# A change to a kernel

A Trainium2 kernel in raw Bass. Each change is traced through the code before it is run; then its result is given, and at the end why.

## The inputs

From the reference program:

~~~python
kernel_name = 'mk_sandwich_d1_jaxref_r4_f5bb2b'
~~~

The reference program's inputs, by name, type and shape:

~~~text
L0_attn_x: float32 [8, 512, 256]
L0_attn_Wqk_t: float32 [256, 256]
L0_attn_Wv_t: float32 [256, 256]
L0_attn_Wo_t: float32 [256, 256]
L0_attn_tau_t: float32 [16, 1, 1]
L0_attn_Wqk_c: float32 [256, 256]
L0_attn_Wv_c: float32 [256, 256]
L0_attn_Wo_c: float32 [256, 256]
L0_attn_tau_c: float32 [8, 1, 1]
L0_attn_ln1_w: float32 [256]
L0_attn_ln1_b: float32 [256]
L0_attn_ln2_w: float32 [256]
L0_attn_ln2_b: float32 [256]
L0_attn_gamma1: float32 [256]
L0_attn_gamma2: float32 [256]
L0_ffn_w_router: float32 [256, 8]
L0_ffn_w1: float32 [8, 256, 1024]
L0_ffn_b1: float32 [8, 1024]
L0_ffn_w2: float32 [8, 1024, 256]
L0_ffn_b2: float32 [8, 256]
~~~

## The kernel

This version passes the check below. Parts that the changes do not touch are left out, as marked.

~~~python
import collections
import math
import struct
from contextlib import ExitStack
import numpy as np
import concourse.bass as bass
from concourse import mybir
B, N, D = 8, 512, 256
H, DH = 16, 16
CH, CDH = 8, 32
NE, HID = 8, 1024
EPS = 1e-5
P = 128
C = N // P
KC = D // P
# ... lines 16 to 20 left out
SINGLES = SUBTILES - 2 * PAIRS
NUNITS = PAIRS + SINGLES
BEGUN = -(-(2 * N * (B - 2) - NE * (2 * SUB - 1)) // (2 * SUB))
LEFT_PAIRS = PAIRS - BEGUN
LEFT = SUBTILES - 2 * BEGUN
# ... lines 26 to 35 left out
PRE_USES, POST_USES, LATE_USES = 7, 18, 4
BEHIND = 3
# ... lines 38 to 40 left out
CONST = {}
# ... lines 42 to 50 left out
VEC = {}
_at = 0
for _name, _width in [("gamma1", D), ("gamma2", D), ("tau_t", H), ("tau_c", 2), ("ln1_w", KC), ("ln1_b", KC),
                      ("ln2_w", KC), ("ln2_b", KC), ("router", KC * NE)]:
    VEC[_name] = (_at, _width)
# ... lines 56 to 73 stand in the diff
    def body(b, par, att=True, early=False, pre=False, post=False, late=False, first=False):
# ... lines 75 to 82 stand in the diff
            if att:
                do["att_end"](b, par, pos, first)
    body(-2, 0, att=False, early=True)
    body(-1, 1, att=False, early=True, pre=True)
    body(0, 0, early=True, pre=True, first=True)
    body(1, 1, early=True, pre=True, post=True)
    with eng.Fori(0, B // 2 - 2) as lap:
        b = 2 * lap + 2
        body(b, 0, early=True, pre=True, post=True, late=True)
        body(b + 1, 1, early=True, pre=True, post=True, late=True)
    body(B - 2, 0, pre=True, post=True, late=True)
    body(B - 1, 1, post=True, late=True)
    for name in ("unit0", "drain0", "unit1", "drain1"):
        do[name](B - 1, 1)
def tail(own):
    do = dict.fromkeys(STEPS, lambda *_: None)
    do.update(own)
    def at_slot(k):
        for name, b in TAIL_AT.get(k, []):
            do[name](b, b % 2)
    return at_slot
def at_least(eng, sem, value):
    if not isinstance(value, int) or value > 0:
        eng.wait_ge(sem, value)
def wait_alone(eng, sem, value, spare):
    eng.wait_ge(sem, value)
    eng.sem_inc(spare, 1)
class Chain:
    def __init__(self, eng, sem, per):
        self.eng, self.sem, self.per, self.n, self.b = eng, sem, per, 0, 0
    def did(self, ins):
        ins.then_inc(self.sem, 1)
        self.n += 1
    def at(self, b):
        assert self.n in (0, self.per), (self.n, self.per)
        self.b, self.n = b, 0
    def wait(self, spare=None):
        self.eng.wait_ge(self.sem, self.b * self.per + self.n)
        if spare is not None:
            self.eng.sem_inc(spare, 1)
def program(nc, x, weights, vecs, consts, experts1, experts2, out):
    f32, bf16, i32, u32 = mybir.dt.float32, mybir.dt.bfloat16, mybir.dt.int32, mybir.dt.uint32
    ACT, ALU, AX = mybir.ActivationFunctionType, mybir.AluOpType, mybir.AxisListType
    ds = bass.ds
# ... lines 127 to 132 left out
    with outer:
# ... lines 134 to 137 left out
        sb, _, sem = make(outer)
        alone = sem("alone")
        X = sb("X", [P, B * C, D], f32)
        KT = sb("KT", [P, NCONST], f32)
        COUNT = sb("COUNT", [P, C + 1, NE], f32)
        RI = sb("RI", [P, SUBTILES, HALVES], i32)
        WI = sb("WI", [P, NUNITS], i32)
        OK = sb("OK", [P, SUBTILES, HALVES], f32)
        DUMP = sb("DUMP", [P, SUBTILES, HALVES], f32)
        FE = sb("FE", [P, SUBTILES], f32)
# ... lines 148 to 150 left out
        def stats(v, chain, src, st, mv, var, signal):
            v.sem_inc(alone, 1)
            for c in range(C):
                chain.did(v.bn_stats(st[:, c, :], src(c)))
            chain.wait(alone)
            for c in range(C):
                chain.did(v.bn_aggr(mv[:, c, :], st[:, c, :]))
            chain.wait()
            v.tensor_scalar_add(var, mv[:, :, 1], EPS).then_inc(signal, 1)
        STATS = 2 * C
        sb, pb, sem = make(outer)
        WB = sb("WB", [P, 4, KC, D], f32)
        VV = sb("VV", [P, NVEC], f32)
        RS = sb("RS", [P, B * C], f32)
        OT = sb("OT", [P, GROUPS, N], f32)
        ON = sb("ON", [P, C, D], f32)
# ... lines 167 to 173 stand in the diff
        GS = sb("GS", [P, 2, P], f32)
        DG = sb("DG", [P, 2, P], f32)
        L = sb("L", [P, 2, CDH], f32)
# ... lines 177 to 193 left out
        HALF = sb("HALF", [P, 2, C], f32)
# ... lines 195 to 202 left out
        mix = ExitStack()
        sb, pb, _ = make(mix)
# ... lines 205 to 230 left out
        pre_links, post_links = sem("pre_links"), sem("post_links")
        z1_ready, rs_ready = sem("z1_ready"), sem("rs_ready")
        qf_ready, sq_ready, qp_ready, np_ready = sem("qf_ready"), sem("sq_ready"), sem("qp_ready"), sem("np_ready")
# ... lines 234 to 239 stand in the diff
        s_full, e_ready, pv_done, po_read = sem("s_full"), sem("e_ready"), sem("pv_done"), sem("po_read")
        on_ready, otn_ready, z2_ready, x2t_ready = sem("on_ready"), sem("otn_ready"), sem("z2_ready"), sem("x2t_ready")
        qc_ready, dg_ready, l_ready, lx_ready, at_ready = (sem("qc_ready"), sem("dg_ready"), sem("l_ready"),
                                                          sem("lx_ready"), sem("at_ready"))
        mb_ready, we_ready, z3_ready, z3t_ready = sem("mb_ready"), sem("we_ready"), sem("z3_ready"), sem("z3t_ready")
        lg_ready, pr_ready, oh_ready, slot_ready = sem("lg_ready"), sem("pr_ready"), sem("oh_ready"), sem("slot_ready")
# ... lines 246 to 257 stand in the diff
        def operand(tile, g):
            first = g % 2 * 4
            return tile[:, g // 2, :].rearrange("p (h n) -> p h n", h=H // KC)[:, first:first + 4]
        def load_keys(eng, g):
            a, first = operand(OPA, g), g % 2 * 4
            v = qs[g // 2].rearrange("k d h n -> (k d) h n")[:, first:first + 4]
            for at, parts in ((0, 3), (3, 2), (5, 1)):
                eng.dma_start(a[DH * at:DH * (at + parts)], v[0:DH * parts]).then_inc(op_loaded[g], 16)
            eng.dma_start(a[6 * DH:6 * DH + 3], ns[:, 4 * g:4 * g + 4, :]).then_inc(op_loaded[g], 16)
        def load_queries(eng, g):
            o, first = operand(OPB, g), g % 2 * 4
# ... lines 269 to 279 stand in the diff
            if isinstance(b, int) and b == 0 and j in (1, 2):
                return PB[:, j - 1, :]
            return PA[:, :]
        def sync_program(sp):
            xv = x.rearrange("(b p c) e -> b p c e", p=P, c=C)
            sp.dma_start(X[:, 0:C, :], xv[0]).then_inc(x_loaded, 16)
# ... lines 286 to 290 left out
            for b in range(1, B):
                sp.dma_start(X[:, C * b:C * b + C, :], xv[b]).then_inc(x_rest, 16)
            sp.wait_ge(setup_pool, 6)
            def store(b, m):
                wait_alone(sp, qp_ready, KC * b + m + 1, alone)
                for g in (2 * m, 2 * m + 1):
                    at_least(sp, op_loaded[g], LOADS * b)
                for k in range(3):
                    sp.dma_start(qs[m][k].rearrange("d h n -> h d n"), QP[:, m, k, :]).then_inc(q_written, 16)
            def store_norms(b):
                at_least(sp, np_ready, b + 1)
                sp.dma_start(ns.rearrange("x h n -> h x n"), NP[:, :, :]).then_inc(q_written, 16)
            def load(b, m):
                wait_alone(sp, q_written, STORES * (b + 1), alone)
                at_least(sp, s_full, UNITS * b - UNITS // 2 * (1 - m))
# ... lines 306 to 309 left out
            def clear(b):
                sp.dma_start(rows.rearrange("(e b p r) f -> b p e (r f)", e=NE, b=B, p=P)[ds(b, 1)]
# ... lines 312 to 319 left out
            def sq(b, par):
# ... lines 321 to 324 left out
            do["sq"] = sq
            return do
        def gpsimd_program(pool):
            g = nc.gpsimd
            two_ones = struct.unpack("<f", struct.pack("<I", 0x3F803F80))[0]
            pool.sem_inc(rows_free, 1)
            g.memset(HALF[:, :, :], -0.5).then_inc(half_ready, 1)
# ... lines 332 to 344 left out
            def qk(m):
                def step(b, par):
                    pool.wait_ge(qf_ready, KC * b + m + 1)
                    g.tensor_tensor(SQ[:, m, :], QF[:, m, :], QF[:, m, :], ALU.mult).then_inc(sq_ready, 1)
# ... lines 349 to 355 stand in the diff
                g.tensor_copy(rss, RS[:, ds(C * b, C)]).then_inc(x1_links, 1)
                pool.wait_ge(x1_links, 2 * b + 2)
                g.tensor_tensor(X1[:, :, :], X[:, ds(C * b, C), :], mus.unsqueeze(2).to_broadcast([P, C, D]), ALU.subtract
                                ).then_inc(x1_ready, 1)
                pool.wait_ge(x1_ready, 2 * b + 1)
                g.tensor_tensor(X1[:, :, :], X1[:, :, :], rss.unsqueeze(2).to_broadcast([P, C, D]), ALU.mult
                                ).then_inc(x1_ready, 1)
            do["residual"] = residual
            def prefix(b, par):
                pool.wait_ge(rows_clear, 16 * (b + 1))
                wait_alone(pool, slot_ready, b + 1, alone)
                for c in range(C):
                    for k in range(2):
                        g.indirect_dma_start(out=rows, out_offset=IND(ap=SLOT[:, k, c:c + 1], axis=0),
                                             in_=PAY[:, c, :], in_offset=None).then_inc(sent, 16)
                pool.wait_ge(sent, 16 * 2 * C * (b + 1))
                pool.sem_inc(rows_free, 1)
            do["prefix"] = prefix
            def norm1(b, par):
                if isinstance(b, int) and b == 0:
                    pool.wait_ge(setup_pool, 4)
                pool.wait_ge(var1_ready, b + 1)
                g.tensor_tensor(SM[:, 3, :, :], SM[:, 0, :, :], HALF[:, 0:2, :], ALU.pow).then_inc(root1_ready, 1)
# ... lines 379 to 395 stand in the diff
            a = nc.scalar
            act.wait_ge(half_ready, 1)
            a.activation(WARM[:, :], HALF[:, 0, :], ACT.Exp)
            act.wait_ge(v_loaded, 32)
            do = {}
            def take(b, j):
                act.wait_ge(pre_full, PRE_USES * b + j + 1)
# ... lines 403 to 405 left out
            def affine(dst, src, w, bias):
                return a.activation(dst, src, ACT.Identity, scale=w, bias=bias)
            def xt(k):
                def step(b, par):
                    take(b, k)
                    affine(XT[:, k, :], bank(b, k), vec("ln1_w")[:, k:k + 1], vec("ln1_b")[:, k:k + 1]).then_inc(pre_free, 1)
                return step
            do["xt0"], do["xt1"] = xt(0), xt(1)
            def qk(m):
                def step(b, par):
                    take(b, 2 + m)
                    at_least(act, sq_ready, KC * b)
                    at_least(act, qp_ready, KC * b)
                    at_least(act, q_written, STORES * b)
                    a.copy(QF[:, m, :], bank(b, 2 + m)).then_inc(qf_ready, 1)
                    a.copy(QP[:, m, 0, :], bank(b, 2 + m)).then_inc(pre_free, 1)
                return step
            do["qk0"], do["qk1"] = qk(0), qk(1)
            def vv(i):
                def step(b, par):
                    take(b, 5 + i)
                    at_least(act, pv_done, SETS * (b - 1))
                    if isinstance(b, int) and b == 0:
                        act.wait_ge(setup_pool, 6)
                    a.copy(VA[:, par, 2 * i:2 * i + 2, :, 0:DH],
                           PA[:, :].rearrange("p (c h d) -> p c h d", c=2, h=H)).then_inc(pre_free, 1)
                return step
            do["v0"], do["v1"] = vv(0), vv(1)
            def sq(b, par):
# ... lines 435 to 438 left out
            do["sq"] = sq
            def ontok(b, par):
                for m in range(KC):
                    a.copy(OTN[:, m, :], takep(b, 4 + m)).then_inc(post_free[m], 1)
            do["ontok"] = ontok
            def x2t(b, par):
# ... lines 445 to 447 left out
            do["x2t"] = x2t
            def qkc(b, par):
# ... lines 450 to 452 left out
            do["qkc"] = qkc
            def mixc(b, par):
                a.copy(MB[:, :, :], takep(b, 14).rearrange("p (k e) -> p k e", k=2)).then_inc(post_free[0], 1)
            do["mix"] = mixc
# ... lines 457 to 467 stand in the diff
                    act.wait_ge(setup_done, 1)
                if pos % 2 == 0:
                    at_least(act, pv_done, SETS * b + s - 1)
# ... lines 471 to 477 left out
            def evacuate(b, g):
                act.wait_ge(pv_done, SETS * b + 2 * g + 2)
                if g == 0:
                    at_least(act, post_full, POST_USES * (b - 1) + C)
# ... lines 482 to 490 left out
            def soft_c(b, par):
# ... lines 492 to 495 left out
            do["soft_c"] = soft_c
            def soft(b, par):
                act.wait_ge(lg_ready, b + 1)
                a.activation(PR[:, :, :], LG[:, :, :], ACT.Exp).then_inc(pr_ready, 1)
            do["soft"] = soft
# ... lines 501 to 507 stand in the diff
                dve.wait_ge(v_loaded, 32)
                dve.wait_ge(w_rest, 16)
                v.tensor_scalar_mul(vec("tau_t"), vec("tau_t"), 2.0 / math.sqrt(DH))
                v.tensor_scalar_mul(vec("tau_c"), vec("tau_c"), 2.0 / math.sqrt(N))
                for k in range(KC):
                    v.tensor_tensor(mat(wo, k), mat(wo, k), vec("gamma1"), ALU.mult)
                    last = v.tensor_tensor(mat(woc, k), mat(woc, k), vec("gamma2"), ALU.mult)
# ... lines 515 to 517 left out
            early = Chain(dve, early_links, 2 * C + 2)
            pre = Chain(dve, pre_links, 2 * KC + 3)
            def take(b, j):
                dve.wait_ge(pre_full, PRE_USES * b + j + 1)
# ... lines 522 to 524 left out
            def xs(b, c, n=1):
                return X[:, ds(C * b + c, n), :]
            do = {}
            def norm1(b, par):
                early.at(b)
# ... lines 530 to 535 left out
                for c in range(C):
                    early.did(v.bn_stats(ST[:, c, :], X[:, ds(C * b + c, 1), :].rearrange("p a e -> p (a e)")))
                early.wait(alone)
                for c in range(C):
                    early.did(v.bn_aggr(MV[:, c, :], ST[:, c, :]))
                early.wait()
                early.did(v.tensor_scalar_add(var[:, 0, :], MV[:, :, 1], EPS))
                v.tensor_scalar(var[:, 1, :], MV[:, :, 1], 1.0 + EPS, EPS * EPS, ALU.mult, ALU.add).then_inc(var1_ready, 1)
                early.did(v.tensor_copy(MU[:, ds(C * b, C)], MV[:, :, 0]))
                early.wait()
            do["norm1"] = norm1
            def z1(b, par):
                r = SM[:, 3, :, :]
                dve.wait_ge(root1_ready, b + 1)
                at_least(dve, pre_full, PRE_USES * (b - 1) + 2)
                for c in range(C):
                    i = v.tensor_scalar(Z1[:, c:c + 1, :], xs(b, c), MV[:, c, 0:1], r[:, 1, c:c + 1],
                                        ALU.subtract, ALU.mult)
                i.then_inc(z1_ready, 1)
                v.tensor_copy(RS[:, ds(C * b, C)], r[:, 0, :]).then_inc(rs_ready, 1)
# ... lines 556 to 558 left out
            def qk(m):
                def step(b, par):
                    if m == 0:
                        pre.at(b)
                    dve.wait_ge(pre_free, PRE_USES * b + 3 + m)
                    pre.did(v.tensor_tensor(QR[:, m, :], QF[:, m, :], QP[:, m, 0, :], ALU.subtract))
                    pre.wait()
                    pre.did(v.tensor_copy(QP[:, m, 1, :], QR[:, m, :]))
                    pre.wait()
                    v.tensor_tensor(QP[:, m, 2, :], QR[:, m, :], QP[:, m, 1, :], ALU.subtract).then_inc(qp_ready, 1)
                return step
            do["split0"], do["split1"] = qk(0), qk(1)
            def sq(b, par):
                take(b, 4)
                v.tensor_copy(NF[:, 0, :], PA[0:H, :]).then_inc(pre_free, 1)
                dve.wait_ge(pre_free, PRE_USES * b + 5)
                pre.did(v.tensor_copy(NP[:, 0, :], NF[:, 0, :]))
                pre.wait()
                pre.did(v.tensor_tensor(NF[:, 1, :], NF[:, 0, :], NP[:, 0, :], ALU.subtract))
                pre.wait()
                pre.did(v.tensor_copy(NP[:, 1, :], NF[:, 1, :]))
                pre.wait()
                v.tensor_tensor(NP[:, 2, :], NF[:, 1, :], NP[:, 1, :], ALU.subtract).then_inc(np_ready, 1)
            do["sq"] = sq
            def untok(half):
                def step(b, par):
                    if half == 0:
                        post.at(b)
                    for c in (2 * half, 2 * half + 1):
                        ps = takep(b, c).rearrange("p (h e) -> p h e", e=32)
                        post.did(v.reciprocal(REC[:, c, :], ps[:, :, DH]))
                        post.wait()
                        v.tensor_tensor(ON[:, c, :].rearrange("p (h e) -> p h e", e=DH), ps[:, :, 0:DH],
# ... lines 592 to 602 stand in the diff
                for i in range(2):
                    v.tensor_tensor(X1[:, 2 * i:2 * i + 2, :], takep(b, 6 + i).rearrange("p (c e) -> p c e", c=2),
# ... lines 605 to 614 stand in the diff
            do["z2"] = z2
            def gram(b, par):
                v.tensor_copy(GS[:, :, :], takep(b, 12)[:, 0:2 * P].rearrange("p (k e) -> p k e", k=2)).then_inc(post_free[0], 1)
                emptied(dve, b, 12)
                v.tensor_tensor(DG[:, :, :], GS[:, :, :], const("ident").unsqueeze(1).to_broadcast([P, 2, P]),
                                ALU.mult).then_inc(dg_ready, 1)
            do["gram"] = gram
            def dist(b, par):
                ps = takep(b, 13)[:, 0:2 * P].rearrange("p (k e) -> p k e", k=2)
                for q in range(4):
                    r = slice(CDH * q, CDH * q + CDH)
                    i = v.tensor_tensor(L[r, :, :], ps[r, :, r], GS[r, :, r], ALU.add)
                    if q < 3:
                        post.did(i)
                i.then_inc(post_free[1], 1)
                emptied(dve, b, 13)
                post.wait()
                for k in range(2):
                    post.did(v.tensor_scalar_mul(L[:, k, :], L[:, k, :], vec("tau_c")[:, k:k + 1]))
                post.wait()
                post.did(v.reduce_max(LS[:, 0, :], L[:, :, :], AX.X))
                post.wait()
                v.tensor_scalar_mul(LS[:, 1, :], LS[:, 0, :], -1.0).then_inc(l_ready, 1)
            do["dist"] = dist
            def mixc(b, par):
                dve.wait_ge(lx_ready, 2 * b + 2)
                post.did(v.reciprocal(LS[:, 3, :], LS[:, 2, :]))
                post.wait()
                for k in range(2):
                    post.did(v.tensor_scalar_mul(LX[:, k, :], LX[:, k, :], LS[:, 3, k:k + 1]))
                post.wait()
                for q in range(4):
                    r = slice(CDH * q, CDH * q + CDH)
                    i = v.tensor_copy(AT[r, :, r], LX[r, :, :])
# ... lines 649 to 675 stand in the diff
                i.then_inc(z3_ready, 1)
            do["chan_norm"] = chan_norm
            def bc(ap):
                return ap.unsqueeze(2).to_broadcast([P, C, NE])
            def logits(b, par):
                late.at(b)
                dve.wait_ge(late_full, LATE_USES * b + 3)
                ps = late_bank(b)[:, 0:C * NE].rearrange("p (c e) -> p c e", e=NE)
                late.did(v.reduce_max(R4[:, 0, :], ps, AX.X))
                late.wait()
                v.tensor_tensor(LG[:, :, :], ps, bc(R4[:, 0, :]), ALU.subtract).then_inc(late_free, 1)
                dve.wait_ge(late_free, LATE_USES * b + 3)
                v.tensor_copy(PAY[:, :, D + 3], const("token").rearrange("p (b c) -> p b c", c=C)[:, ds(b, 1), :]
                              .rearrange("p a c -> p (a c)")).then_inc(lg_ready, 1)
            do["logits"] = logits
            def top(b, par):
                dve.wait_ge(pr_ready, b + 1)
                late.did(v.reduce_sum(R4[:, 1, :], PR[:, :, :], AX.X))
                late.wait()
                late.did(v.reciprocal(R4[:, 2, :], R4[:, 1, :]))
                late.wait()
                late.did(v.tensor_tensor(PR[:, :, :], PR[:, :, :], bc(R4[:, 2, :]), ALU.mult))
                late.wait(alone)
                for c in range(C):
                    late.did(v.max(TOP[:, c, :], PR[:, c, :]))
                late.wait(alone)
                for c in range(C):
                    late.did(v.max_index(TI[:, c, :], TOP[:, c, :], PR[:, c, :]))
                late.wait()
                late.did(v.tensor_copy(TF[:, :, 0:2], TI[:, :, 0:2]))
                late.wait()
                iota = const("iota8").rearrange("p (c e) -> p c e", e=NE)
                for k in range(2):
                    late.did(v.tensor_tensor(OH[:, k, :, :], iota, bc(TF[:, :, k]), ALU.is_equal))
                late.did(v.tensor_copy(PAY[:, :, D:D + 2], TOP[:, :, 0:2]))
                late.did(v.tensor_copy(PAY[:, :, D + 2], TF[:, :, 0]))
                late.wait()
                v.tensor_tensor(OH[:, 2, :, :], OH[:, 0, :, :], OH[:, 1, :, :], ALU.add).then_inc(oh_ready, 1)
            do["top"] = top
            def prefix(b, par):
                dve.wait_ge(late_full, LATE_USES * b + 4)
                v.tensor_copy(PX[:, :, :, :], late_bank(b)[:, 0:2 * C * NE].rearrange("p (k c e) -> p k c e", k=2, c=C)
                              ).then_inc(late_free, 1)
                dve.wait_ge(late_free, LATE_USES * b + 4)
                for c in range(C):
                    late.did(v.tensor_tensor(COUNT[:, c + 1, :], COUNT[:, c, :], PX[:, 1, c, :], ALU.add))
                    late.wait()
                late.did(v.tensor_tensor(RK[:, 0, :, :], COUNT[:, 0:C, :], PX[:, 0, :, :], ALU.add))
                late.wait()
                late.did(v.tensor_copy(COUNT[:, 0, :], COUNT[:, C, :]))
                late.did(v.tensor_tensor(RK[:, 0, :, :], RK[:, 0, :, :],
                                         const("region").rearrange("p (c e) -> p c e", e=NE), ALU.add))
                late.wait()
                for k in range(2):
                    late.did(v.tensor_tensor(RK[:, 1 + k, :, :], RK[:, 0, :, :], OH[:, k, :, :], ALU.mult))
                late.wait()
                late.did(v.reduce_sum(SF[:, :, :], RK[:, 1:3, :, :], AX.X))
                late.wait()
                v.tensor_copy(SLOT[:, :, :], SF[:, :, :]).then_inc(slot_ready, 1)
            do["prefix"] = prefix
            def begin(b, par):
                if isinstance(b, int) and b == B - 3:
                    fill_begun(nc, dve, table_links, begun_ready, COUNT, const, QR[:, :, :].rearrange("p k n -> p (k n)"), TAKEN, tables)
            do["begin"] = begin
            def rest(b, par):
                fill_tables(nc, dve, table_links, tables_ready, COUNT, TAKEN, const,
                            OT[:, :, :].rearrange("p g n -> p (g n)"), tables)
            do["tables"] = rest
            return do
        def tensor_program(pe):
            t = nc.tensor
            ident = const("ident")
            pe.wait_ge(v_loaded, 32)
            def give(b, j):
                if isinstance(b, int) and b == 0 and j < 4:
# ... lines 751 to 764 stand in the diff
                pe.wait_ge(post_free[j % 2], BANK * b + j // 2 + 1)
                return PB[:, j % 2, :]
            do = {}
            def pv(b, par, s, jc):
                g, jp = s // 2, s % 2
                if jc == 0:
                    pe.wait_ge(e_ready, UNITS * b + 4 * s + 4)
                    if s == 0:
                        pe.wait_ge(pre_free, PRE_USES * (b + 1))
                    if jp == 0:
                        at_least(pe, po_read, GROUPS * b + g)
# ... lines 776 to 780 left out
            def att(b, par, pos, first):
# ... lines 782 to 785 left out
                for i in range(2):
                    h = 2 * (pos % 2) + i
                    u = 4 * s + h
                    at_least(pe, e_ready, UNITS * b + u - 1)
# ... lines 790 to 804 left out
            def xt(k):
                def step(b, par):
                    pe.wait_ge(z1_ready, b + 1)
                    ps = give(b, k)
                    for c in range(C):
                        i = t.transpose(ps[:, c * P:c * P + P], Z1[:, c, k * P:k * P + P], ident)
                    i.then_inc(pre_full, 1)
                return step
            do["xt0"], do["xt1"] = xt(0), xt(1)
            def qk(m):
                def step(b, par):
                    ps = give(b, 2 + m)
                    if isinstance(b, int) and b == 0:
                        pe.wait_ge(w_loaded, 16)
                    for k in range(KC):
                        i = t.matmul(ps[:, :], mat(wqk, k, slice(m * P, m * P + P)), XT[:, k, :], start=(k == 0), stop=(k == KC - 1))
                    i.then_inc(pre_full, 1)
                return step
            do["qk0"], do["qk1"] = qk(0), qk(1)
            def sq(b, par):
# ... lines 825 to 829 left out
            do["sq"] = sq
            def vv(i):
                def step(b, par):
                    ps = give(b, 5 + i)
                    for c in range(2):
                        for k in range(KC):
                            cc = 2 * i + c
                            ins = t.matmul(ps[:, c * D:c * D + D], XT[:, k, cc * P:cc * P + P], mat(wv, k),
                                           start=(k == 0), stop=(k == KC - 1))
                    ins.then_inc(pre_full, 1)
                return step
            do["v0"], do["v1"] = vv(0), vv(1)
            def untok(half):
                def step(b, par):
                    pe.wait_ge(po_read, GROUPS * (b + 1))
                    if isinstance(b, int) and b == B - 1:
                        pe.wait_ge(late_free, LATE_USES * b)
                    for c in (2 * half, 2 * half + 1):
                        ps = givep(b, c)
                        for g in range(GROUPS):
                            i = t.transpose(ps[:, g * P:g * P + P], OT[:, g, c * P:c * P + P], ident)
                        i.then_inc(post_full, 1)
                return step
            do["untok0"], do["untok1"] = untok(0), untok(1)
            def ontok(b, par):
# ... lines 855 to 861 left out
            do["ontok"] = ontok
# ... lines 863 to 871 left out
            def proj(b, par):
                if isinstance(b, int) and b == 0:
                    pe.wait_ge(setup_done, 1)
                emptied(pe, b, 4)
                emptied(pe, b, 5)
                rows_times(b, 6, OTN, lambda k: mat(wo, k))
            do["proj"] = proj
            def x2t(b, par):
# ... lines 880 to 885 left out
            do["x2t"] = x2t
            def qkc(b, par):
# ... lines 888 to 890 left out
            do["qkc"] = qkc
            def gram(b, par):
# ... lines 893 to 900 left out
            do["gram"] = gram
            def dist(b, par):
# ... lines 903 to 908 left out
            do["dist"] = dist
# ... lines 910 to 915 left out
            do["mix"] = mixc
            def weff(b, par):
# ... lines 918 to 923 left out
                i.then_inc(post_full, 1)
            do["weff"] = weff
            def chan(b, par):
# ... lines 927 to 940 stand in the diff
                for c in range(C):
                    for k in range(KC):
                        i = t.matmul(ps[:, c * NE:c * NE + NE], Z3T[:, k, c * P:c * P + P], vec("router")[:, k * NE:k * NE + NE],
                                     start=(k == 0), stop=(k == KC - 1))
                i.then_inc(late_full, 1)
            do["logits"] = logits
            def prefix(b, par):
# ... lines 948 to 952 left out
            do["prefix"] = prefix
            return do
        tables = (RI, WI, OK, DUMP, FE)
        mix.close()
        begun = dict(begun_ready=begun_ready, pre_full=pre_full, pre_free=pre_free, q_written=q_written, s_full=s_full,
                     rows_clear=rows_clear, pv_done=pv_done, po_read=po_read, late_free=late_free)
        apart = ExitStack()
        with apart:
            experts = stage2(nc, make(apart), tables, tables_ready, const, rows, ys, experts1, experts2, begun)
# ... lines 962 to 990 left out
        stage3(nc, make, X, const, ys, out)
# ... lines 992 to 1002 left out
def fill_begun(nc, dve, table_links, begun_ready, COUNT, const, free, TAKEN, tables):
    v, ALU, AX = nc.vector, mybir.AluOpType, mybir.AxisListType
    RI, WI, OK, DUMP, FE = tables
    U, at = BEGUN, [0]
    def take(*shape):
        n = math.prod(shape)
        at[0] += n
        flat = free[:, at[0] - n:at[0]]
# ... lines 1011 to 1017 left out
    over, full, start, ends = take(NE, most), take(NE), take(NE), take(NE)
# ... lines 1019 to 1022 left out
    link(v.reduce_sum(full, over, AX.X))
    link(v.tensor_tensor(cube, full.unsqueeze(1).to_broadcast([P, NE, NE]),
                         const("before").rearrange("p (v u) -> p v u", v=VE)[:, 0:NE, 0:NE], ALU.mult))
    link(v.reduce_sum(start, cube, AX.X))
    link(v.tensor_tensor(ends, start, full, ALU.add))
    link(v.tensor_scalar(start, start, -1.0, float(U), ALU.mult, ALU.add))
# ... lines 1029 to 1031 left out
    link(v.tensor_tensor(held, unit.unsqueeze(2).to_broadcast([P, U, NE]), ends.unsqueeze(1).to_broadcast([P, U, NE]), ALU.is_ge))
    link(v.reduce_sum(expert, held, AX.X))
    link(v.tensor_tensor(held, held, full.unsqueeze(1).to_broadcast([P, U, NE]), ALU.mult))
    link(v.reduce_sum(passed, held, AX.X))
    link(v.tensor_tensor(passed, unit, passed, ALU.subtract))
# ... lines 1037 to 1047 left out
def fill_tables(nc, dve, table_links, tables_ready, COUNT, TAKEN, const, free, tables):
    v, ALU, AX = nc.vector, mybir.AluOpType, mybir.AxisListType
    RI, WI, OK, DUMP, FE = (x[:, (2 if i != 1 else 1) * BEGUN:] for i, x in enumerate(tables))
    S, at = LEFT, [0]
# ... lines 1052 to 1084 left out
    unit, offset, split, step = take(S), take(S), take(SINGLES), take(SINGLES)
# ... lines 1086 to 1128 left out
def stage2(nc, made, tables, tables_ready, const, rows, ys, experts1, experts2, begun):
# ... lines 1130 to 1132 left out
    RI, WI, OK, DUMP, FE = tables
    sb, pb, sem = made
# ... lines 1135 to 1139 left out
    WIDE = 2 * SUB
# ... lines 1141 to 1182 left out
    def sync(sp):
        sp.wait_ge(begun["begun_ready"], 1)
        sp.wait_ge(begun["pre_full"], PRE_USES * B)
        sp.wait_ge(begun["q_written"], STORES * B)
        for t in range(NUNITS):
# ... lines 1188 to 1193 left out
            sp.dma_start(WG1[:, :], experts1[bass.ds(row, P), :]).then_inc(w1_loaded, 16)
# ... lines 1195 to 1200 left out
            sp.dma_start(WG2[:, :], experts2[bass.ds(row, P), :]).then_inc(w2_loaded, 16)
    def gpsimd(pool, do):
        g = nc.gpsimd
        at_slot = tail(do)
        def gather_rows(t):
            if t == 0:
                pool.wait_ge(begun["begun_ready"], 1)
                pool.wait_ge(begun["pre_full"], PRE_USES * B)
# ... lines 1209 to 1226 left out
        def weigh_bias(t):
# ... lines 1228 to 1234 left out
            g.tensor_tensor(BW[:, t % 2, 0:n, :], WG2[:, HC * D:].unsqueeze(1).to_broadcast([P, n, D]),
                            G[:, t % 2, 0:n].unsqueeze(2).to_broadcast([P, n, D]), ALU.mult).then_inc(b2_ready, 1)
        def begin(b, par):
# ... lines 1238 to 1326 left out
    def vector(dve, do):
# ... lines 1328 to 1338 left out
        def note(t):
# ... lines 1340 to 1349 left out
            notes.wait()
            notes.did(v.scalar_tensor_tensor(share, e0, FE[:, s:s + 1], less, ALU.is_equal, ALU.mult))
            notes.did(v.tensor_tensor(place, other, token, ALU.add))
            notes.wait()
            notes.did(v.tensor_tensor(G[:, r, 0:n], share, w1, ALU.add))
            notes.did(v.tensor_tensor(place, place, valid, ALU.mult))
            notes.wait()
            v.tensor_tensor(DI[:, r, 0:n], place, dump, ALU.add).then_inc(g_ready, 1)
# ... lines 1358 to 1409 left out
    def tensor(pe, do):
# ... lines 1411 to 1413 left out
        def first(t, j):
# ... lines 1415 to 1422 left out
            for c in range(n * j, n * j + n):
                at = c % n * w
# ... lines 1425 to 1437 left out
        def second(t, c):
# ... lines 1439 to 1448 left out
            for i in range(blocks_of(t)):
                for a, o in terms:
                    at = j * WIDE + c % n * w + i * P
# ... lines 1452 to 1456 left out
        def unit0(*_):
            pe.wait_ge(begun["pre_free"], PRE_USES * B)
            pe.wait_ge(begun["late_free"], LATE_USES * (B - 2))
# ... lines 1460 to 1476 left out
def stage3(nc, make, X, const, ys, out):
# ... lines 1478 to 1484 left out
    with ctx:
        sb, pb, sem = make(ctx)
# ... lines 1487 to 1490 left out
        R = sb("RF", [P, 4, B, C], f32)
        POW = sb("POWF", [P, C], f32)
        S = pb("S", [P, SLOTS, C, D], f32)
# ... lines 1494 to 1525 left out
        def _(pool):
# ... lines 1527 to 1529 left out
            for i, (b, c, n) in enumerate(CHUNKS):
                var, nmean, r, bias = (R[:, q, b, c:c + n] for q in range(4))
                pool.wait_ge(var_ready, 2 * i + 2)
                g.tensor_tensor(r, var, POW[:, 0:n], ALU.pow).then_inc(powers, 1)
                pool.wait_ge(powers, i + 2)
                g.tensor_tensor(bias, nmean, r, ALU.mult).then_inc(scaled, 1)
        @block.vector
        def _(dve):
            v = nc.vector
            at = [0]
# ... lines 1540 to 1542 left out
            def add(i):
# ... lines 1544 to 1547 left out
            for i, (b, c, n) in enumerate(CHUNKS):
# ... lines 1549 to 1551 left out
                dve.wait_ge(links, at[0])
                for a in range(c, c + n):
                    link(v.bn_aggr(MV[:, b, a, :], ST[:, b, a, :]))
                dve.wait_ge(links, at[0])
# ... lines 1556 to 1568 left out
def constants():
    a = np.zeros((P, NCONST), np.float32)
    def put(name, value):
        at, w = CONST[name]
# ... lines 1573 to 1594 left out
def kernel(**inputs):
# ... lines 1596 to 1605 left out
    for name, value in [("gamma1", g["gamma1"]), ("gamma2", g["gamma2"]), ("tau_t", g["tau_t"].reshape(-1)),
# ... lines 1607 to 1610 left out
        at, w = VEC[name]
# ... lines 1612 to 1628 left out
~~~

## The check

Each version is built for the chip and then run in the instruction-level simulator with its race detector on. The run must end, and the outputs must be finite and agree with the reference within bounds. A version can fail by a data race, a semaphore race, a deadlock, NaN or inf, wrong values, a read of memory that it has not written, or a refusal by the build. The simulator fills memory that was never written with NaN and refuses most reads of bytes that still belong to an earlier tile. The race detector takes semaphore waits and drains, with what follows from them, as order. Queue order serves between TensorE's matmuls and transposes, except in the row-tile case below; on another engine it does not order a compute instruction's write after an earlier compute instruction's read, whatever the distance. It also counts as data races, when nothing orders them, two engines on one PSUM bank and 32-partition quadrant, reads included; two matmuls from different row tiles of one tiling mode into one bank and quadrant; and two Pool instructions in which different Q7 cores both read or both write the same 16 partitions, the cores being counted from each operand's start partition. A wait on an engine's compute instruction covers its earlier compute instructions. Most reads of SBUF or PSUM bytes last written under another tensor's name are refused, padding included.

## Change 1, to the kernel above

~~~diff
--- before.py
+++ after.py
@@ -56,18 +56,20 @@
     _at += _width
 NVEC = _at
 EARLY_AT = {8: ['norm1'], 9: ['z1']}
-PRE_AT = {0: ['xt0'], 1: ['xt1'], 2: ['qk0'], 3: ['qk1', 'split0'], 4: ['split1'], 7: ['sq'], 14: ['v0'], 15: ['v1']}
+PRE_AT = {0: ['xt0'], 1: ['xt1'], 2: ['qk0'], 3: ['qk1'], 4: ['split0'], 6: ['split1', 'sq'], 14: ['v0'], 15: ['v1']}
 POST_AT = {2: ['residual', 'untok0'], 3: ['untok1'], 4: ['ontok'], 5: ['proj'], 6: ['z2'], 8: ['x2t'], 9: ['qkc'], 10: ['gram'],
-           11: ['dist'], 12: ['soft_c'], 13: ['mix'], 14: ['weff'], 15: ['chan']}
-LATE_AT = {0: ['chan_add', 'chan_stats'], 1: ['chan_norm'], 4: ['z3t'], 5: ['logits'], 6: ['soft'], 8: ['top'], 11: ['prefix'], 12: ['begin']}
+           11: ['dist'], 12: ['soft_c'], 14: ['mix'], 15: ['weff']}
+LATE_AT = {0: ['chan'], 1: ['chan_add'], 4: ['chan_stats'], 5: ['chan_norm'], 7: ['z3t0'], 8: ['z3t1'], 9: ['logits'], 10: ['soft'],
+           11: ['top'], 13: ['prefix', 'begin']}
 STEPS = [name for at in (EARLY_AT, PRE_AT, POST_AT, LATE_AT) for names in at.values() for name in names] + ['tables']
-TAIL_AT = {1: [('chan_add', B - 2)], 3: [('chan_stats', B - 2)], 6: [('chan_norm', B - 2)], 8: [('z3t', B - 2), ('residual', B - 1)],
-           10: [('logits', B - 2)], 11: [('soft', B - 2)], 12: [('top', B - 2)], 15: [('prefix', B - 2)],
-           16: [('untok0', B - 1)], 17: [('untok1', B - 1)], 19: [('ontok', B - 1)], 21: [('proj', B - 1)], 24: [('z2', B - 1)],
-           25: [('x2t', B - 1)], 27: [('qkc', B - 1)], 29: [('gram', B - 1)], 31: [('dist', B - 1)], 32: [('soft_c', B - 1)],
-           34: [('mix', B - 1)], 36: [('weff', B - 1)], 38: [('chan', B - 1)], 40: [('chan_add', B - 1)], 42: [('chan_stats', B - 1)],
-           44: [('chan_norm', B - 1)], 46: [('z3t', B - 1)], 48: [('logits', B - 1)], 49: [('soft', B - 1)], 50: [('top', B - 1)],
-           54: [('prefix', B - 1)], 57: [('tables', B - 1)]}
+TAIL_AT = {0: [('chan', B - 2)], 2: [('chan_add', B - 2)], 4: [('chan_stats', B - 2)], 7: [('chan_norm', B - 2)],
+           9: [('z3t0', B - 2), ('residual', B - 1)], 10: [('z3t1', B - 2)], 11: [('logits', B - 2)], 12: [('soft', B - 2)],
+           13: [('top', B - 2)], 16: [('prefix', B - 2)],
+           17: [('untok0', B - 1)], 18: [('untok1', B - 1)], 20: [('ontok', B - 1)], 22: [('proj', B - 1)], 25: [('z2', B - 1)],
+           26: [('x2t', B - 1)], 28: [('qkc', B - 1)], 30: [('gram', B - 1)], 32: [('dist', B - 1)], 33: [('soft_c', B - 1)],
+           36: [('mix', B - 1)], 38: [('weff', B - 1)], 40: [('chan', B - 1)], 42: [('chan_add', B - 1)], 43: [('chan_stats', B - 1)],
+           45: [('chan_norm', B - 1)], 47: [('z3t0', B - 1)], 48: [('z3t1', B - 1)], 49: [('logits', B - 1)], 50: [('soft', B - 1)],
+           51: [('top', B - 1)], 55: [('prefix', B - 1)], 58: [('tables', B - 1)]}
 def schedule(eng, own):
     do = dict.fromkeys(STEPS + ["att", "att_end", "unit0", "drain0", "unit1", "drain1"], lambda *_: None)
     do.update(own)
@@ -75,8 +77,8 @@
         for pos in range(2 * SETS):
             if att:
                 do["att"](b, par, pos, first)
-            for flag, at, of, of_par in ((early, EARLY_AT, b + 2, par), (pre, PRE_AT, b + 1, 1 - par), (late, LATE_AT, b - 2, par),
-                                         (post, POST_AT, b - 1, 1 - par)):
+            for flag, at, of, of_par in ((post, POST_AT, b - 1, 1 - par), (late, LATE_AT, b - 2, par), (early, EARLY_AT, b + 2, par),
+                                         (pre, PRE_AT, b + 1, 1 - par)):
                 for name in at.get(pos, []):
                     if flag:
                         do[name](of, of_par)
@@ -167,7 +169,7 @@
         REC = sb("REC", [P, C, H], f32)
         OTN = sb("OTN", [P, KC, N], f32)
         ST2 = sb("ST2", [P, C, 6], f32)
-        MV2 = sb("MV2", [P, C, 2], f32)
+        MV2 = sb("MV2", [P, 2, C, 2], f32)
         SM2 = sb("SM2", [P, 6, C], f32)
         X1 = sb("X1", [P, C, D], f32)
         Z3T = sb("Z3T", [P, KC, N], f32)
@@ -234,6 +236,7 @@
         pre_full, pre_free = sem("pre_full"), sem("pre_free")
         post_full = sem("post_full")
         late_full, late_free, late_links = sem("late_full"), sem("late_free"), sem("late_links")
+        end_links = sem("end_links")
         post_free = [sem("post_free0"), sem("post_free1")]
         q_written = sem("q_written")
         op_loaded = [sem(f"op_loaded{g}") for g in range(GROUPS)]
@@ -246,12 +249,14 @@
         table_links = sem("table_links")
         rows_clear, x1_ready, x1_links = sem("rows_clear"), sem("x1_ready"), sem("x1_links")
         half_ready = sem("half_ready")
-        sent, rows_free = sem("sent"), sem("rows_free")
+        sent, rows_free, x1_added = sem("sent"), sem("rows_free"), sem("x1_added")
         var1_ready, root1_ready = sem("var1_ready"), sem("root1_ready")
         var2_ready, root2_ready = sem("var2_ready"), sem("root2_ready")
+        var3_ready, root3_ready = sem("var3_ready"), sem("root3_ready")
         begun_ready, tables_ready = sem("begun_ready"), sem("tables_ready")
         w_rest = sem("w_rest")
-        post = Chain(None, post_links, 3 * STATS + 2 * C + 10)
+        post = Chain(None, post_links, STATS + C + 9)
+        ends = Chain(None, end_links, 2 * STATS + C)
         late = Chain(None, late_links, 3 * C + 15)
         def emptied(eng, b, j):
             eng.wait_ge(post_free[j % 2], BANK * b + j // 2 + 2)
@@ -269,11 +274,11 @@
             for at, part in ((5, 2), (4, 1), (3, 1), (2, 0), (1, 0), (0, 0)):
                 eng.dma_start(o[DH * at:DH * at + DH], qs[g // 2][part][:, first:first + 4]).then_inc(op_loaded[g], 16)
             eng.dma_start(o[6 * DH + 3:6 * DH + 6], ns[:, 4 * g:4 * g + 4, :]).then_inc(op_loaded[g], 16)
-        def others_emptied(pe, b, j):
+        def others_emptied(pe, b):
             if isinstance(b, int) and b + BEHIND >= B:
                 pe.wait_ge(pre_free, PRE_USES * B)
             else:
-                pe.wait_ge(pre_free, PRE_USES * (b + BEHIND) + (4 if j == 0 else 5))
+                pe.wait_ge(pre_free, PRE_USES * (b + BEHIND) + 5)
         def late_bank(b):
             return PB[:, 0, :] if isinstance(b, int) and b >= B - 2 else PA[:, :]
         def bank(b, j):
@@ -349,7 +354,7 @@
                 return step
             do["qk0"], do["qk1"] = qk(0), qk(1)
             def residual(b, par):
-                at_least(pool, z3_ready, b)
+                at_least(pool, x1_added, b)
                 mus, rss = SM2[:, 4, :], SM2[:, 5, :]
                 pool.wait_ge(rs_ready, b + 1)
                 g.tensor_copy(mus, MU[:, ds(C * b, C)]).then_inc(x1_links, 1)
@@ -379,17 +384,18 @@
                 if isinstance(b, int) and b == 0:
                     rest_of_setup()
             do["norm1"] = norm1
-            def root(b, n):
-                pool.wait_ge(var2_ready, 3 * b + n + 1)
+            def proj(b, par):
+                pool.wait_ge(var2_ready, b + 1)
                 g.tensor_tensor(SM2[:, 3, :], SM2[:, 0, :], HALF[:, 0, :], ALU.pow).then_inc(root2_ready, 1)
-            def proj(b, par):
-                root(b, 0)
             do["proj"] = proj
+            def end_root(b, n):
+                pool.wait_ge(var3_ready, 2 * b + n + 1)
+                g.tensor_tensor(SM2[:, 2, :], SM2[:, 1, :], HALF[:, 0, :], ALU.pow).then_inc(root3_ready, 1)
             def chan(b, par):
-                root(b, 1)
+                end_root(b, 0)
             do["chan"] = chan
             def chan_stats(b, par):
-                root(b, 2)
+                end_root(b, 1)
             do["chan_stats"] = chan_stats
             return do
         def scalar_program(act):
@@ -457,11 +463,12 @@
             def weff(b, par):
                 a.copy(WE[:, :, :], takep(b, 15).rearrange("p (k e) -> p k e", k=2)).then_inc(post_free[1], 1)
             do["weff"] = weff
-            def z3t(b, par):
-                for k in range(KC):
+            def z3t(k):
+                def step(b, par):
                     act.wait_ge(late_full, LATE_USES * b + k + 1)
                     a.copy(Z3T[:, k, :], late_bank(b)).then_inc(late_free, 1)
-            do["z3t"] = z3t
+                return step
+            do["z3t0"], do["z3t1"] = z3t(0), z3t(1)
             def att(b, par, pos, first):
                 s = pos // 2
                 if first and pos == 0:
@@ -501,7 +508,7 @@
             return do
         def vector_program(dve):
             v = nc.vector
-            post.eng = late.eng = dve
+            post.eng = ends.eng = late.eng = dve
             for i in range(2):
                 dve.sem_inc(post_free[i], 1)
             def scales():
@@ -592,11 +599,16 @@
                                         REC[:, c, :].unsqueeze(2).to_broadcast([P, H, DH]), ALU.mult).then_inc(post_free[c % 2], 1)
                 return step
             do["untok0"], do["untok1"] = untok(0), untok(1)
-            def stats2(b, src):
-                stats(v, post, src, ST2, MV2, SM2[:, 0, :], var2_ready)
-            def root2(b, n):
-                dve.wait_ge(root2_ready, 3 * b + n + 1)
-                return MV2, SM2[:, 3, :]
+            def post_stats(src):
+                stats(v, post, src, ST2, MV2[:, 0, :, :], SM2[:, 0, :], var2_ready)
+            def end_stats(src):
+                stats(v, ends, src, ST2, MV2[:, 1, :, :], SM2[:, 1, :], var3_ready)
+            def post_root(b):
+                dve.wait_ge(root2_ready, b + 1)
+                return MV2[:, 0, :, :], SM2[:, 3, :]
+            def end_root(b, n):
+                dve.wait_ge(root3_ready, 2 * b + n + 1)
+                return MV2[:, 1, :, :], SM2[:, 2, :]
             def proj(b, par):
                 dve.wait_ge(x1_ready, 2 * (b + 1))
                 dve.sem_inc(alone, 1)
@@ -605,10 +617,10 @@
                                     X1[:, 2 * i:2 * i + 2, :], ALU.add).then_inc(post_free[i], 1)
                 emptied(dve, b, 6)
                 emptied(dve, b, 7)
-                stats2(b, lambda c: X1[:, c, :])
+                post_stats(lambda c: X1[:, c, :])
             do["proj"] = proj
             def z2(b, par):
-                mv, r = root2(b, 0)
+                mv, r = post_root(b)
                 for c in range(C):
                     i = v.tensor_scalar(Z2[:, c, :], X1[:, c, :], mv[:, c, 0:1], r[:, c:c + 1], ALU.subtract, ALU.mult)
                 i.then_inc(z2_ready, 1)
@@ -649,27 +661,27 @@
                 i.then_inc(at_ready, 1)
             do["mix"] = mixc
             def chan(b, par):
+                ends.at(b)
                 for i in range(2):
                     v.tensor_tensor(X1[:, 2 * i:2 * i + 2, :], takep(b, 16 + i).rearrange("p (c e) -> p c e", c=2),
                                     X1[:, 2 * i:2 * i + 2, :], ALU.add).then_inc(post_free[i], 1)
                 emptied(dve, b, 16)
                 emptied(dve, b, 17)
-                stats2(b, lambda c: X1[:, c, :])
+                end_stats(lambda c: X1[:, c, :])
             do["chan"] = chan
             def chan_add(b, par):
-                post.b = b
-                mv, r = root2(b, 1)
+                mv, r = end_root(b, 0)
                 for c in range(C):
-                    post.did(v.tensor_scalar(X1[:, c, :], X1[:, c, :], mv[:, c, 0:1], r[:, c:c + 1], ALU.subtract, ALU.mult))
-                post.wait()
-                post.did(v.tensor_tensor(xs(b, 0, C), xs(b, 0, C), X1[:, :, :], ALU.add))
+                    ends.did(v.tensor_scalar(X1[:, c, :], X1[:, c, :], mv[:, c, 0:1], r[:, c:c + 1], ALU.subtract, ALU.mult))
+                ends.wait()
+                v.tensor_tensor(xs(b, 0, C), xs(b, 0, C), X1[:, :, :], ALU.add).then_inc(x1_added, 1)
             do["chan_add"] = chan_add
             def chan_stats(b, par):
-                post.wait()
-                stats2(b, lambda c: X[:, ds(C * b + c, 1), :].rearrange("p a e -> p (a e)"))
+                dve.wait_ge(x1_added, b + 1)
+                end_stats(lambda c: X[:, ds(C * b + c, 1), :].rearrange("p a e -> p (a e)"))
             do["chan_stats"] = chan_stats
             def chan_norm(b, par):
-                mv, r = root2(b, 2)
+                mv, r = end_root(b, 1)
                 dve.wait_ge(rows_free, b + 1)
                 for c in range(C):
                     i = v.tensor_scalar(PAY[:, c:c + 1, 0:D], xs(b, c), mv[:, c, 0:1], r[:, c:c + 1], ALU.subtract, ALU.mult)
@@ -751,14 +763,12 @@
                     at_least(pe, pre_free, KC if j >= KC else 0)
                 else:
                     at_least(pe, pre_free, PRE_USES * b + j)
-                if j == 4:
-                    at_least(pe, late_free, LATE_USES * (b - BEHIND) + 3)
                 if j == 5:
                     at_least(pe, late_free, LATE_USES * (b - BEHIND) + 4)
                 return bank(b, j)
             def give_late(b, j):
-                if j in (0, 3):
-                    others_emptied(pe, b, j)
+                if j == 0:
+                    others_emptied(pe, b)
                 at_least(pe, late_free, LATE_USES * b + j)
                 return late_bank(b)
             def givep(b, j):
@@ -927,14 +937,15 @@
                 emptied(pe, b, 15)
                 rows_times(b, 16, X2T, lambda k: WE[:, k, :])
             do["chan"] = chan
-            def z3t(b, par):
-                pe.wait_ge(z3_ready, b + 1)
-                for k in range(KC):
+            def z3t(k):
+                def step(b, par):
+                    pe.wait_ge(z3_ready, b + 1)
                     ps = give_late(b, k)
                     for c in range(C):
                         i = t.transpose(ps[:, c * P:c * P + P], PAY[:, c, k * P:k * P + P], ident)
                     i.then_inc(late_full, 1)
-            do["z3t"] = z3t
+                return step
+            do["z3t0"], do["z3t1"] = z3t(0), z3t(1)
             def logits(b, par):
                 pe.wait_ge(late_free, LATE_USES * b + KC)
                 ps = give_late(b, 2)
~~~

### Trace

1. The hunks.
   - Schedule tables: `chan` moves from post to late. `split0`, `split1`, `sq` and all late steps get new positions. `z3t` becomes `z3t0`/`z3t1`. Tail slots shift, and slot 0 is now used.
   - `schedule`: order inside a position is now post, late, early, pre.
   - `MV2` gains a dimension of 2, which is 32 bytes per partition.
   - New semaphores: `end_links`, `x1_added`, `var3_ready`, `root3_ready`. The `post` chain shrinks and an `ends` chain is added.
   - `others_emptied` always uses +5. `give` drops its j == 4 wait, and `give_late` keeps the wait only at j == 0.
   - Pool: `residual` waits on `x1_added`, and the roots are split between SM2 rows 0/3 and 1/2.
   - ACT and PE: `z3t` is split in two.
   - DVE: post and end statistics are separated, and `chan_add` signals `x1_added`.

2. Chain totals. `ends` is `2 * STATS + C` = 16 + 4 = 20. `chan` does 8, `chan_add` does 4 and `chan_stats` does 8, giving 20. `post` is 8 + 4 + 9 = 21: untok 4, proj 8, dist 3 + 2 + 1, mix 1 + 2, giving 21. For b = 0 the last `ends` wait is 20. For b = 1, `ends.at(1)` starts at 20 and its first wait is 24. Both asserts see 0 or the full count.

3. Which batches run? Late with b - 2 runs 0 to 3 in the loop bodies 2 to 5, then 4 in body 6, 5 in body 7, and 6 and 7 in the tail. `chan` has no other caller, so each batch gets it once. `ends.at(b)` comes first in each batch, and `chan_add` and `chan_stats` follow in the same body, so the lap expression stays valid.

4. Bank PA, shared by pre and late. In body k, pre handles k+1 and late handles k-2. On PE the order is xt0, xt1, qk0, qk1, sq (position 6), then z3t0 (7), z3t1 (8), logits (9), prefix (13), then v0 (14) and v1 (15).
   - z3t0 waits `pre_free` ≥ 7(k+1)+5, which is the DVE read of sq.
   - The later late uses wait `late_free` ≥ 4b+1, +2, +3 in turn.
   - v0 waits `late_free` ≥ 4(k-2)+4.

   Does the dropped j == 4 wait leave sq unguarded? The previous late batch was drained before the previous v0 by that j == 5 wait, and sq follows v0 through `pre_free`. Pre batch 2 computes 4·(-1)+4 = 0, correctly no wait. For late batch 5, `b + BEHIND >= B` selects 7·8 = 56, after all pre uses.

5. PB. `chan(k-1)` takes uses 16 and 17 at position 0 of body k+1, and `untok0(k)` comes at position 2. `givep` for use 0 waits `post_free[0]` ≥ 9k+1, which includes the initial increment and all nine even uses of the batch before, chan's among them. In the tail, z3t0(6) writes PB[0] after `z3_ready`, whose DVE producer follows the chan read. untok0(7) also waits `late_free` ≥ 28, and prefix(6) at slot 16 precedes slot 17.

6. X1 has one copy. chan(k-1) at position 0, chan_add at 1, Pool residual(k) at 2. Pool now waits `x1_added` ≥ k, and chan_add(k-1) makes the k-th increment on the instruction that last reads X1. Does `chan_stats`, still to come, read X1? It reads `X[:, ds(C * b + c, 1), :]`, another tensor. Pool's rewrite of `mus` and `rss` follows its old reads through x1_ready, proj, chan_add and x1_added.

7. ST2 is still shared by both statistics. On DVE, chan_stats(k-1) at position 4 is followed by proj(k) at 5. The new bn_stats would overwrite bytes that bn_aggr reads, and queue order does not cover that. In `stats`, `chain.wait()` after the bn_aggr loop makes DVE wait for all of them before the variance add, so the overwrite is ordered.

8. MV2 half 1. chan_add reads it; `ends.wait()` and then `x1_added` precede the second bn_aggr. chan_norm(b) reads it, and chan(b+1) overwrites it in the next body. Between them DVE's logits waits `late_full` ≥ 4b+3, and PE reached that after `z3_ready`, which covers chan_norm. Half 0: z2 reads, z2_ready goes to PE, and DVE gram waits on later PE work before the next proj.

9. SM2 rows. Pool overwrites row 2 only after a later `var3_ready`, incremented by a DVE instruction behind the old readers. DVE overwrites row 1 only after waiting root3_ready, so Pool's read is over. Rows 0 and 3 follow the same pattern with var2/root2. The waits 2b+1 and 2b+2 match two increments per batch, with each next increment gated by the root. Rows 1 and 2 have no other printed user.

10. PAY and X. chan_norm waits `rows_free` ≥ b+1, and prefix(b-1) in Pool gives that after `sent`. PE's transposes of the old PAY precede the DVE logits wait. chan_add writes X(b) after residual read it, by x1_ready, and chan_stats reads X after its own `x1_added` wait.

11. Deadlock: every engine follows one step order, so dependences that all point backward close no cycle. Pool chan waits DVE chan in the same step. proj at 5 comes before chan_norm at 5, and chan_norm's root is at 4. split0 at 4 follows qk0 at 2. PE sq at 6 follows Pool qk1 at 3. v0 at 14 follows prefix at 13. DVE z1 at 9 follows Pool norm1 at 8. Of the steps in the tables SP has only sq; it moves from 7 to 6, and SP's own order is unchanged. None of the edges listed here points forward.

12. `begin` now shares position 13 but stands behind `prefix` in the list. QR, its scratch, was last used by split1 in body 6; body 7 has no pre. prefix has already waited for its COUNT copy. It runs only at batch 5, as before.

13. Tail: slots 0 and 58 must be visited by `at_slot`, and the callers are left out. Slot order is sound on the printed lines: chan 0, add 2, stats 4, norm 7, z3t0 9 with residual(7) behind it, which needs x1_added ≥ 7 from slot 2. tables at 58 follows prefix at 55. OT, its scratch, was last read by untok at 18.

14. Operands: `MV2[:, 1, :, :]` gives [P, C, 2], so `mv[:, :, 1]` and `mv[:, c, 0:1]` keep their old shapes. Pool touches only SBUF, in keeping with the Trainium skill's PSUM page, which bars GpSimd from PSUM. Four more semaphores are small against the 256 on the core, of which some are reserved, though the total is left out.

15. Weighing: no printed line fails. The riskiest new access is the ST2 and MV2 reuse between the interleaved statistics, closed by `chain.wait()` in `stats` and by the split halves. The remaining doubt is the unseen slot callers. The forecast is a pass.

Verdict before the run: it passes the check (chance of passing: 82 in 100).

### Result

The version passed the check. It also gave the right result on a Trainium2 chip.

## Why change 1 passed

A near version failed with a data race:

~~~text
RaceCondition: Single-core race (core 0)
WRITE(SM2) without proper synchronization with prior op READ(SM2) which is Pool instruction #35, but this WRITE is only synchronized with Pool instructions through #32.
Prior Instruction I-1147 :  PL TensorTensor wait:S[var2_ready]>=R[Pool_tmp_1144] out=[dt.float32@SM2_set+12:[[24, 128], [1, 4]]] in=[dt.float32@SM2_set:[[24, 128], [1, 4]], dt.float32@HALF_set:[[8, 128], [1, 4]]] op=AluOpType.pow  update:S[root2_ready]++1
[cut]
~~~

From that version to this one (the hunks that bear on the fault; 3 others are left out):

~~~diff
--- before.py
+++ after.py
@@ -384,15 +385,16 @@
                     rest_of_setup()
             do["norm1"] = norm1
-            def root(b, n):
-                pool.wait_ge(var2_ready, 3 * b + n + 1)
+            def proj(b, par):
+                pool.wait_ge(var2_ready, b + 1)
                 g.tensor_tensor(SM2[:, 3, :], SM2[:, 0, :], HALF[:, 0, :], ALU.pow).then_inc(root2_ready, 1)
-            def proj(b, par):
-                root(b, 0)
             do["proj"] = proj
+            def end_root(b, n):
+                pool.wait_ge(var3_ready, 2 * b + n + 1)
+                g.tensor_tensor(SM2[:, 2, :], SM2[:, 1, :], HALF[:, 0, :], ALU.pow).then_inc(root3_ready, 1)
             def chan(b, par):
-                root(b, 1)
+                end_root(b, 0)
             do["chan"] = chan
             def chan_stats(b, par):
-                root(b, 2)
+                end_root(b, 1)
             do["chan_stats"] = chan_stats
             return do
@@ -598,9 +600,14 @@
                 return step
             do["untok0"], do["untok1"] = untok(0), untok(1)
-            def stats2(chain, src):
-                stats(v, chain, src, ST2, MV2, SM2[:, 0, :], var2_ready)
-            def root2(b, n):
-                dve.wait_ge(root2_ready, 3 * b + n + 1)
-                return MV2, SM2[:, 3, :]
+            def post_stats(src):
+                stats(v, post, src, ST2, MV2[:, 0, :, :], SM2[:, 0, :], var2_ready)
+            def end_stats(src):
+                stats(v, ends, src, ST2, MV2[:, 1, :, :], SM2[:, 1, :], var3_ready)
+            def post_root(b):
+                dve.wait_ge(root2_ready, b + 1)
+                return MV2[:, 0, :, :], SM2[:, 3, :]
+            def end_root(b, n):
+                dve.wait_ge(root3_ready, 2 * b + n + 1)
+                return MV2[:, 1, :, :], SM2[:, 2, :]
             def proj(b, par):
                 dve.wait_ge(x1_ready, 2 * (b + 1))
@@ -611,8 +618,8 @@
                 emptied(dve, b, 6)
                 emptied(dve, b, 7)
-                stats2(post, lambda c: X1[:, c, :])
+                post_stats(lambda c: X1[:, c, :])
             do["proj"] = proj
             def z2(b, par):
-                mv, r = root2(b, 0)
+                mv, r = post_root(b)
                 for c in range(C):
                     i = v.tensor_scalar(Z2[:, c, :], X1[:, c, :], mv[:, c, 0:1], r[:, c:c + 1], ALU.subtract, ALU.mult)
@@ -672,8 +679,8 @@
             def chan_stats(b, par):
                 dve.wait_ge(x1_added, b + 1)
-                stats2(ends, lambda c: X[:, ds(C * b + c, 1), :].rearrange("p a e -> p (a e)"))
+                end_stats(lambda c: X[:, ds(C * b + c, 1), :].rearrange("p a e -> p (a e)"))
             do["chan_stats"] = chan_stats
             def chan_norm(b, par):
-                mv, r = root2(b, 2)
+                mv, r = end_root(b, 1)
                 dve.wait_ge(rows_free, b + 1)
                 for c in range(C):
~~~

The tightest place is position 5. `schedule` now runs post before late, so DVE issues `proj` of the newer batch ahead of `chan_norm` of the older one. The older batch's `chan_stats` at position 4 has only just asked Pool for a power, and DVE first waits for that power in `chan_norm`.

In the near version both statistics wrote `SM2[:, 0, :]`, and Pool read that row for every root. The variance write of `proj` could therefore land before Pool had read the variance of `chan_stats`. The message shows this shape: a Pool `pow`, I-1147, with input at `SM2_set`, output at `SM2_set+12` (row 3) and update `root2_ready`. A write of SM2 is ordered only through Pool #32, while that read is #35. The message does not name the writer, but the printed order fits the variance add in `proj`: its `x1_ready` wait covers Pool through `residual` at position 2, and the two squares of `qk0` and `qk1` stand between that and the `pow` of `chan_stats`, as #33 and #34 stand between #32 and #35.

Here `end_stats` writes `SM2[:, 1, :]`, Pool reads it into row 2, and `var3_ready`/`root3_ready` serve that path alone. Row 0 is rewritten only after `post_root` in `z2` has waited for its reader. In the kernel before the change, `chan_norm` stood at position 1, so its wait preceded `proj`.

The deciding rule comes from the check and the message: a write after another engine's read needs a wait that covers the read.

The trace in hindsight. The forecast was right. Step 9 decided it: separate rows for the two statistics, and a root wait before each row is rewritten. Step 11 noted that "proj at 5 comes before chan_norm at 5", the order that breaks a shared row, but used it only against deadlock. Step 15 ranked ST2 and MV2 reuse as riskiest; the near run points to SM2, which step 15 does not name.



Step 5 rests on the unprinted value of BANK, and step 13 on the unprinted callers of `at_slot`. The passing run settles the slot-caller doubt for the simulator, and the chip run gave the right result.

To carry over. When steps of two batches are interleaved on one engine, check each shared scratch row sent to another engine: the wait for that engine's read must come before the other batch's next write, or the rows must be separate.
